# A change to a kernel

A Trainium2 kernel in raw Bass. Each change is traced through the code before it is run; then its result is given, and at the end why.

## The inputs

From the reference program:

~~~python
kernel_name = 'mk_cond_seq_d1_seqx_r4_d685b3'
~~~

The reference program's inputs, by name, type and shape:

~~~text
x: float32 [8, 256, 288]
cond_1152: float32 [8, 288]
L0_cond_w_mod: float32 [288, 1728]
L0_cond_b_mod: float32 [1728]
L0_cond_w_qkv: float32 [288, 864]
L0_cond_b_qkv: float32 [864]
L0_cond_g_q: float32 [18]
L0_cond_g_k: float32 [18]
L0_cond_w_proj: float32 [288, 288]
L0_cond_b_proj: float32 [288]
L0_cond_w1: float32 [288, 1152]
L0_cond_b1: float32 [1152]
L0_cond_w2: float32 [1152, 288]
L0_cond_b2: float32 [288]
~~~

## The kernel

This version passes the check below. Parts that the changes do not touch are left out, as marked.

~~~python
from contextlib import ExitStack
import concourse.bass as bass
from concourse import mybir
F32 = mybir.dt.float32
F32R = mybir.dt.float32r
I32 = mybir.dt.int32
ACT = mybir.ActivationFunctionType
ALU = mybir.AluOpType
AX = mybir.AxisListType
P = 128
SEQS, SEQ, H = 8, 256, 288
NH = 16
HD = H // NH
MLP = 4 * H
TILES = SEQ // P
UNITS = NH // 2
GROUPS = NH // 4
FT = MLP // P
MU = (FT + 1) // 2
TAIL = H - 2 * P
TAIL3 = 3 * TAIL
STACK = TAIL3 + 2
ZW = 2 * P + TAIL3
OW = ZW + 2 * P
KM = H // 3
HALF = 64
SHIFT = 3 * HD
SROWS = SHIFT + 1
VW = 32
NMOD = 6 * H
EPS = 1e-6
SCORE_BOUND = 60.0
RSQRT_MAGIC = float(0x5F3759DF)
RSQRT_STEPS_V = 10
RSQRT_STEPS = 12
W_QKV, W_PROJ, W_1 = 0, 3 * H, 4 * H
W_ALL = 4 * H + MLP
QK = 2 * H
def dit_block(nc, x, condT, w_mod, b_mod, w_qkv, b_qkv, g_q, g_k, w_proj, b_proj, w1, b1, w2, b2,
# ... lines 40 to 42 left out
    with ExitStack() as ctx:
        def sb(name, shape, dt=F32):
            return ctx.enter_context(nc.sbuf_tensor(name, shape, dt))
        def sem(name):
            return ctx.enter_context(nc.semaphore(name))
# ... lines 48 to 57 left out
        def carve(start, *shape):
            size = shape[0] * shape[1]
            return arena[:, start:start + size].rearrange("p (u n) -> p u n", u=shape[0]), start + size
        at = 0
        prob, at = carve(at, 4, 4 * SEQ)
        o_norm, at = carve(at, TILES, H)
        xv_mlp, at = carve(at, 3, SEQ)
        attn, at = carve(at, GROUPS, SEQ)
        assert at <= 3 * W_ALL
        at = 3 * W_ALL
        squares, at = carve(at, 2, QK)
        qk_norm, at = carve(at, 2, QK)
        q_gained, at = carve(at, 2, H)
        hidden, at = carve(at, 2, 2 * SEQ)
        assert at <= 3 * W_ALL + 3 * NMOD
        at = 3 * W_ALL + 3 * NMOD
# ... lines 74 to 80 left out
        z = sb("z", [P, TILES, ZW])
        xv_qkv = sb("xv_qkv", [P, 3, SEQ])
        gate2 = sb("gate2", [P, H])
        xs_hi = [sb(f"xs_hi_{n}", [P, 2, SEQ], F32R) for n in ("qkv", "mlp")]
        xs_lo = [sb(f"xs_lo_{n}", [P, 2, SEQ], F32R) for n in ("qkv", "mlp")]
        xs_tail = [sb(f"xs_tail_{n}", [STACK, SEQ], F32R) for n in ("qkv", "mlp")]
        o_split = sb("o_split", [P, TILES, OW], F32R)
        o_stack = sb("o_stack", [P, TILES, 4 * P], F32R)
        o_tail = sb("o_tail", [STACK, SEQ], F32R)
        qk_stack = sb("qk_stack", [P, TILES, 2, NH, HALF], F32R)
        qT = sb("qT", [P, UNITS, SEQ], F32R)
        kT = sb("kT", [P, UNITS, SEQ], F32R)
        v_ext = sb("v_ext", [P, TILES, NH, VW])
        hid_hi = sb("hid_hi", [P, 2, 2 * SEQ], F32R)
        hid_lo = sb("hid_lo", [P, 2, 2 * SEQ], F32R)
        ident = sb("ident", [P, P])
        ident_r = sb("ident_r", [P, P], F32R)
# ... lines 98 to 106 left out
        gain = sb("gain", [P, HD])
        bound = sb("bound", [P, 1])
        flag = sb("flag", [P, 1], I32)
        minus_half = sb("minus_half", [P, 2 * NH])
        three_halves = sb("three_halves", [P, 2 * NH])
        table_in = sb("table_in", [P, 1])
        table_out = sb("table_out", [P, 1])
        ln_stats = sb("ln_stats", [P, TILES, 6])
        ln_mv = sb("ln_mv", [P, TILES, 2])
        ln_var = sb("ln_var", [P, TILES])
        ln_rstd = sb("ln_rstd", [P, TILES])
        qk_sum = sb("qk_sum", [P, 2 * NH])
        qk_var = sb("qk_var", [P, TILES, 2 * NH])
        half_v, qk_half = sb("half_v", [P, 2 * NH]), sb("qk_half", [P, 2 * NH])
        square_v, qk_square = sb("square_v", [P, 2 * NH]), sb("qk_square", [P, 2 * NH])
        qk_rstd = sb("qk_rstd", [P, TILES, 2 * NH])
        o_recip = sb("o_recip", [P, NH])
        neg_max = sb("neg_max", [P, TILES, NH])
        shiftT = sb("shiftT", [NH, SEQ])
        psum = ctx.enter_context(nc.psum_tensor("psum", [P, 8, 512], F32))
        hidden_bank = (2, 5)
        def score_bank(u):
            return 4 if u == 1 else 0 if u >= 2 and u % 2 == 0 else 2
        ln_bank = (6, 3)
        s_const = sem("constants_made")
        s_ident0, s_ident = sem("identity_zeroed"), sem("identity_ready")
        s_cond, s_g = sem("cond_loaded"), sem("gains_loaded")
        s_modraw, s_qkvraw, s_projraw, s_w1raw, s_w2raw = (sem(f"{n}_loaded") for n in ("w_mod", "w_qkv", "w_proj", "w1", "w2"))
        s_setup, s_bias0 = sem("vector_setup_step"), sem("bias_rows_zeroed")
        s_centred, s_low = sem("w_qkv_centred"), sem("full_tiles_low_halves")
        s_qkvhi, s_projhi, s_w1hi, s_w2hi = (sem(f"{n}_rounded") for n in ("w_qkv", "w_proj", "w1", "w2"))
        s_wqkv, s_wproj, s_w1, s_w2 = (sem(f"{n}_split") for n in ("w_qkv", "w_proj", "w1", "w2"))
        s_tanh, s_silu = sem("tanh_done"), sem("silu_ready")
        s_modmm, s_gatemm = sem("mod_products_done"), sem("gate_products_done")
        s_mod, s_gate, s_stored = sem("mod_columns_ready"), sem("gate_rows_ready"), sem("gate_rows_stored")
        s_gain, s_flag = sem("gain_ready"), sem("flag_ready")
        s_x, s_xres, s_g1, s_g2 = sem("x_loaded"), sem("x_res_loaded"), sem("gate1_loaded"), sem("gate2_loaded")
        both = ("qkv", "mlp")
        s_stats = [sem(f"ln_stats_{n}") for n in both]
        s_aggr = [sem(f"ln_aggregated_{n}") for n in both]
        s_var = [sem(f"ln_variance_{n}") for n in both]
        s_rstd = [sem(f"ln_rstd_{n}") for n in both]
        s_z = [sem(f"z_ready_{n}") for n in both]
        s_modc = [sem(f"mod_copied_{n}") for n in both]
        s_zT = [sem(f"z_transposed_{n}") for n in both]
        s_xv = [sem(f"x_modulated_{n}") for n in both]
        s_xs = [sem(f"x_split_{n}") for n in both]
        s_qkv = sem("qkv_done")
        s_sq, s_v = sem("squares_done"), sem("v_read")
        s_qsum, s_qvar, s_qrstd = sem("square_sums_done"), sem("qk_variance"), sem("qk_rstd_ready")
        s_newton_v, s_newton = sem("vector_newton_step"), sem("pool_newton_step")
        s_qkn, s_qg = sem("qk_normalised"), sem("q_gained_ready")
        s_qround, s_stack = sem("qk_rounded"), sem("qk_stack_ready")
        s_st, s_stq, s_stk = sem("stack_tile_done"), sem("q_stack_transposed"), sem("k_stack_transposed")
        s_qT, s_kT = sem("qT_written"), sem("kT_written")
        s_score, s_exp = sem("scores_done"), sem("exp_done")
        s_pv, s_attn = sem("attn_group_done"), sem("attn_group_read")
        s_oT, s_recip, s_on = sem("attn_transposed"), sem("row_sums_inverted"), sem("o_normalised")
        s_oround, s_os = sem("o_rounded"), sem("o_split_ready")
        s_oback, s_ostack = sem("o_transposed"), sem("o_stack_written")
        s_proj, s_pg, s_x2 = sem("proj_done"), sem("proj_gated"), sem("x2_ready")
        s_x2c = sem("x2_handed_on")
        s_up, s_gelu = sem("mlp_up_done"), sem("gelu_done")
        s_hs, s_down = sem("hidden_split"), sem("mlp_down_done")
        s_yg, s_y, s_out = sem("mlp_gated"), sem("y_ready"), sem("y_stored")
        s_ms, s_mx = sem("shift_scores_done"), sem("shift_maxima_done")
        s_mT, s_mc, s_md = sem("maxima_transposed"), sem("maxima_copied"), sem("shift_rows_written")
        block = ctx.enter_context(nc.Block())
        def passes(engine, body):
            body(0, True, False, False)
            body(1, True, True, False)
            with engine.Fori(2, SEQS - 1) as p:
                body(p, True, True, True)
            body(SEQS - 1, False, True, True)
        def dense(pe, dst, hi, lo, tail, cols, act_moves):
            terms = [(hi(0), w_hi[:, 0, cols]), (hi(1), w_hi[:, 1, cols]),
                     (hi(0), w_lo[:, 0, cols]), (hi(1), w_lo[:, 1, cols]),
                     (lo(0), w_hi[:, 0, cols]), (lo(1), w_hi[:, 1, cols]),
                     (tail, w_tail[:, cols])]
            for n, (a, w) in enumerate(terms):
                lhsT, rhs = (w, a) if act_moves else (a, w)
                last = nc.tensor.matmul(dst, lhsT, rhs, start=(n == 0), stop=(n == len(terms) - 1))
            return last
        @block.sync
        def _(sp):
            def row(v):
                return v.rearrange("(o n) -> o n", o=1)
# ... lines 194 to 214 left out
            for s in (s_wproj, s_w1, s_w2):
                sp.wait_ge(s, 1)
            def body(p, more, prev, older):
                with sp.If(needs_shift > 0):
                    sp.wait_ge(s_mc, p + 1)
# ... lines 220 to 231 left out
                sp.dma_start(gate1[:, 0, :], gate_scratch[bass.ds(p, 1), 0:H].broadcast_to((P, H))).then_inc(s_g1, 16)
                if prev:
                    load_gate2(p - 1)
            def load_gate2(m):
                sp.wait_ge(s_yg, m * TILES)
                sp.dma_start(gate2[:, :], gate_scratch[bass.ds(m, 1), H:2 * H].broadcast_to((P, H))).then_inc(s_g2, 16)
            def store(m):
                sp.wait_ge(s_y, m * TILES + TILES)
                sp.dma_start(out_seqs[m], y[:, :, :]).then_inc(s_out, 16)
            passes(sp, body)
            store(SEQS - 2)
            load_gate2(SEQS - 1)
            store(SEQS - 1)
            sp.wait_ge(s_out, 16 * SEQS)
        @block.gpsimd
        def _(pool):
            nc.gpsimd.memset(ident[:, :], 0.0).then_inc(s_ident0, 1)
            nc.gpsimd.memset(three_halves[:, :], 1.5)
            nc.gpsimd.memset(minus_half[:, :], -0.5).then_inc(s_const, 1)
            pool.wait_ge(s_ident0, 1)
            nc.gpsimd.affine_select(out=ident[:, :], in_=ident[:, :], compare_op=ALU.not_equal, fill=1.0, base=0,
                                    pattern=[[-1, P]], channel_multiplier=1).then_inc(s_ident, 1)
            def power(s_in, s_result, dst, src, n):
                pool.wait_ge(s_in, n)
                nc.gpsimd.tensor_tensor(dst, src, minus_half[:, 0:src.shape[1]], ALU.pow).then_inc(s_result, 1)
            def ln_power(which, n):
                power(s_var[which], s_rstd[which], ln_rstd[:, :], ln_var[:, :], n + 1)
            def copy_mod(which, n):
                pool.wait_ge(s_mod, 1)
                pool.wait_ge(s_xv[which], 3 * n)
                nc.gpsimd.tensor_copy(mod_cur[which][:, :, :], mod_all[:, 2 * which:2 * which + 2, :, n]).then_inc(s_modc[which], 1)
            def qk_rsqrt(q):
                steps = q * RSQRT_STEPS
                var, r = qk_var[:, 1, :], qk_rstd[:, 1, :]
                pool.wait_ge(s_qvar, q * TILES + 2)
                pool.wait_ge(s_qkn, q * TILES)
                nc.gpsimd.tensor_tensor(qk_half[:, :], var, minus_half[:, :], ALU.mult)
                nc.gpsimd.tensor_scalar(r.bitcast(I32), var.bitcast(I32), -0.5, RSQRT_MAGIC, ALU.mult, ALU.add).then_inc(s_newton, 1)
                for i in range(3):
                    pool.wait_ge(s_newton, steps + 4 * i + 1)
                    nc.gpsimd.tensor_tensor(qk_square[:, :], r, r, ALU.mult).then_inc(s_newton, 1)
                    pool.wait_ge(s_newton, steps + 4 * i + 2)
                    nc.gpsimd.tensor_tensor(qk_square[:, :], qk_square[:, :], qk_half[:, :], ALU.mult).then_inc(s_newton, 1)
                    pool.wait_ge(s_newton, steps + 4 * i + 3)
                    nc.gpsimd.tensor_tensor(qk_square[:, :], qk_square[:, :], three_halves[:, :], ALU.add).then_inc(s_newton, 1)
                    pool.wait_ge(s_newton, steps + 4 * i + 4)
                    last = nc.gpsimd.tensor_tensor(r, r, qk_square[:, :], ALU.mult)
                    if i < 2:
                        last.then_inc(s_newton, 1)
                last.then_inc(s_qrstd, 1)
            def qk_gain(q, t):
                n = q * TILES + t
                pool.wait_ge(s_qkn, n + 1)
                nc.gpsimd.tensor_tensor(
                    q_gained[:, t, :].rearrange("p (h d) -> p h d", d=HD),
                    qk_norm[:, t, 0:H].rearrange("p (h d) -> p h d", d=HD),
                    gain[:, :].rearrange("p (o d) -> p o d", o=1).broadcast_to((P, NH, HD)), ALU.mult).then_inc(s_qg, 1)
            def split_low(i, c, n, s_hi, s_split):
                cols, low = slice(c, c + n), slice(2 * TAIL, STACK)
                pool.wait_ge(s_hi, 1)
                nc.gpsimd.tensor_tensor(w_lo[:, :, cols], raw_w[:, 0:2, cols], w_hi[:, :, cols], ALU.subtract).then_inc(s_low, 1)
                pool.wait_ge(s_low, i + 1)
                nc.gpsimd.tensor_tensor(w_tail[low, cols], raw_w[low, 2, cols], w_tail[low, cols], ALU.subtract).then_inc(s_split, 1)
            pool.wait_ge(s_const, 2)
            ln_power(0, 0)
            split_low(0, W_PROJ, H, s_projhi, s_wproj)
            pool.wait_ge(s_wproj, 1)
            split_low(1, W_1, MLP, s_w1hi, s_w1)
            pool.wait_ge(s_w1, 1)
            pool.wait_ge(s_gain, 1)
            for t in range(TILES):
                if t == 1:
                    qk_rsqrt(0)
                qk_gain(0, t)
            def body(p, more, prev, older):
                if more:
                    ln_power(0, p + 1)
                    copy_mod(0, p + 1)
                    qk_gain(p + 1, 0)
                    qk_rsqrt(p + 1)
                    qk_gain(p + 1, 1)
                ln_power(1, p)
                copy_mod(1, p)
            passes(pool, body)
        @block.tensor
        def _(pe):
            pe.wait_ge(s_silu, 1)
            pe.wait_ge(s_modraw, 32)
            def mod_product(dst, lhs, rhs):
                for k in range(3):
                    rows = KM + (k == 2)
                    last = nc.tensor.matmul(dst, lhs(k, rows), rhs(k, rows), start=(k == 0), stop=(k == 2))
                return last
            for i, kind in enumerate((0, 1, 3, 4)):
                for j in range(3):
                    parts = [(0, P, j * P)] if j < 2 else [(r * TAIL, TAIL, 2 * P) for r in range(3)]
                    for row0, m, col0 in parts:
                        at = (3 * i + j) * SEQS
                        last = mod_product(psum[row0:row0 + m, 7, at:at + SEQS],
                                           lambda k, rows: raw_mod[0:rows, k, kind * H + col0:kind * H + col0 + m],
                                           lambda k, rows: silu[0:rows, k, :])
            last.then_inc(s_modmm, 1)
            def ln_transpose(which, n, j):
                pe.wait_ge(s_z[which], n + 1)
                rows = P if j < 2 else TAIL3
                for t in range(TILES):
                    last = nc.tensor.transpose(psum[0:rows, ln_bank[which] + j % 2, t * P:(t + 1) * P],
                                               z[:, t, j * P:j * P + rows], ident[:, :])
                last.then_inc(s_zT[which], 1)
            def qkv(q, t, parts=range(3)):
                pe.wait_ge(s_xs[0], 3 * q + 3)
                tok = slice(t * P, (t + 1) * P)
                for c in parts:
                    last = dense(pe, psum[:, 3 * t + c, 0:H], lambda k: xs_hi[0][:, k, tok],
                                 lambda k: xs_lo[0][:, k, tok], xs_tail[0][:, tok],
                                 slice(W_QKV + c * H, W_QKV + (c + 1) * H), False)
                if parts[-1] == 2:
                    last.then_inc(s_qkv, 1)
            def stack_transpose(q, n):
                i, t = n // TILES, n % TILES
                pe.wait_ge(s_stack, q * TILES + t + 1)
                for c, s_done, s_read in ((0, s_stq, s_qT), (1, s_stk, s_kT)):
                    if n > 0:
                        pe.wait_ge(s_read, 4 * q + n)
                    for k in range(4):
                        u = 4 * i + k
                        last = nc.tensor.matmul(
                            psum[:, 6 + c, k * P:(k + 1) * P],
                            qk_stack[:, t, c, 2 * u:2 * u + 2, :].rearrange("p h r -> p (h r)"),
                            ident_r[:, :], start=True, stop=True)
                    last.then_inc(s_done, 1)
            def scores(p, u):
# ... lines 364 to 366 left out
                if u >= 3:
                    pe.wait_ge(s_exp, UNITS * p + (u - 1 if u >= 4 else 1))
                two = score_bank(u)
                for kt in range(TILES):
                    for j in range(2):
                        rows = slice(HALF * j, HALF * j + SROWS)
                        last = nc.tensor.matmul(psum[:, two + j, kt * SEQ:(kt + 1) * SEQ],
                                                kT[rows, u, kt * P:(kt + 1) * P], qT[rows, u, :],
                                                start=True, stop=True)
                last.then_inc(s_score, 1)
            def values(p, g):
                pe.wait_ge(s_exp, UNITS * p + 2 * g + 2)
                if g >= 2:
                    pe.wait_ge(s_attn, GROUPS * p + g - 1)
                for kt in range(TILES):
                    for c in range(4):
                        u, j = 2 * g + c // 2, c % 2
                        last = nc.tensor.matmul(
                            psum[32 * c:32 * c + 32, 4 + g % 2, 0:SEQ], v_ext[:, kt, 4 * g + c, :],
                            prob[:, u % 4, j * 2 * SEQ + kt * SEQ:j * 2 * SEQ + (kt + 1) * SEQ],
                            start=(kt == 0), stop=(kt == TILES - 1))
                last.then_inc(s_pv, 1)
            def o_back(p, t):
                pe.wait_ge(s_os, p * TILES + t + 1)
                if t == 0:
                    pe.wait_ge(s_on, p * TILES + TILES)
                else:
                    pe.wait_ge(s_ostack, 4 * p + 2 * t)
                for i, c in enumerate((0, P, ZW, ZW + P)):
                    nc.tensor.matmul(psum[:, 6, i * P:(i + 1) * P], o_split[:, t, c:c + P], ident_r[:, :],
                                     start=True, stop=True)
                nc.tensor.matmul(psum[0:TAIL3, 7, 0:P], o_split[:, t, 2 * P:ZW], ident_r[:, :],
                                 start=True, stop=True).then_inc(s_oback, 1)
            def project(p, t):
                pe.wait_ge(s_ostack, 4 * p + 4)
                dense(pe, psum[:, 6 + t, 0:H], lambda k: o_stack[:, t, k * P:(k + 1) * P],
                      lambda k: o_stack[:, t, (2 + k) * P:(3 + k) * P], o_tail[:, t * P:(t + 1) * P],
                      slice(W_PROJ, W_PROJ + H), False).then_inc(s_proj, 1)
            def unit_tiles(i):
                return range(2 * i, min(2 * i + 2, FT))
            def up(m, i):
                if i >= 2:
                    pe.wait_ge(s_gelu, MU * m + i - 1)
                for f in unit_tiles(i):
                    last = dense(pe, psum[:, hidden_bank[i % 2], (f % 2) * SEQ:(f % 2 + 1) * SEQ],
                                 lambda k: xs_hi[1][:, k, :], lambda k: xs_lo[1][:, k, :], xs_tail[1][:, :],
                                 slice(W_1 + f * P, W_1 + (f + 1) * P), True)
                last.then_inc(s_up, 1)
            def down(m, i):
                pe.wait_ge(s_hs, MU * m + i + 1)
                for t in range(TILES):
                    if i == 0:
                        nc.tensor.matmul(psum[:, t, 0:H], ones_r[:, :], b2_rows[:, :], start=True, stop=False)
                    for f in unit_tiles(i):
                        tok = slice((f % 2) * SEQ + t * P, (f % 2) * SEQ + (t + 1) * P)
                        for n, (a, w) in enumerate(((hid_hi, w2_hi), (hid_hi, w2_lo), (hid_lo, w2_hi))):
                            last = nc.tensor.matmul(psum[:, t, 0:H], a[:, i % 2, tok], w[:, f, :],
                                                    start=False, stop=(f == FT - 1 and n == 2))
                last.then_inc(s_down, 1)
            def mlp(m, qk_read, behind, whole=False):
                pe.wait_ge(s_xs[1], 3 * m + 3)
                up(m, 0)
                up(m, 1)
                if qk_read is not None:
                    pe.wait_ge(s_qkn, qk_read)
                for i in range(MU - 1):
                    down(m, i)
                    if i + 2 < MU:
                        up(m, i + 2)
                    behind(i)
                if whole:
                    down(m, MU - 1)
            pe.wait_ge(s_mod, 1)
            pe.wait_ge(s_ident, 1)
            ln_transpose(0, 0, 0)
            ln_transpose(0, 0, 1)
            pe.wait_ge(s_xv[0], 1)
            ln_transpose(0, 0, 2)
            for i, kind in enumerate((2, 5)):
                last = mod_product(psum[0:SEQS, 4 + i, 0:H], lambda k, rows: silu[0:rows, k, :],
                                   lambda k, rows: raw_mod[0:rows, k, kind * H:(kind + 1) * H])
            last.then_inc(s_gatemm, 1)
            pe.wait_ge(s_wqkv, 1)
            qkv(0, 0)
            pe.wait_ge(s_gate, 1)
            qkv(0, 1)
            pe.wait_ge(s_xv[0], 3)
            pe.wait_ge(s_const, 2)
            for n in range(3):
                stack_transpose(0, n)
            pe.wait_ge(s_flag, 1)
            needs_shift = pe.value_load(flag[0:1, 0:1], min_val=0, max_val=1)
            def body(p, more, prev, older):
                pe.wait_ge(s_v, p * TILES + TILES)
                pe.wait_ge(s_qkn, p * TILES + TILES)
                if prev:
                    pe.wait_ge(s_xv[1], 3 * p)
                if older:
                    pe.wait_ge(s_gelu, (p - 1) * MU)
                def finish():
                    if older:
                        down(p - 2, MU - 1)
                with pe.If(needs_shift > 0):
                    finish()
                    stack_transpose(p, 3)
                    if older:
                        pe.wait_ge(s_yg, (p - 1) * TILES)
                    pe.wait_ge(s_qT, 4 * p + 4)
                    pe.wait_ge(s_kT, 4 * p + 4)
                    for n in range(TILES * GROUPS):
                        t, g = n // GROUPS, n % GROUPS
                        if n >= 2:
                            pe.wait_ge(s_mx, TILES * GROUPS * p + n - 1)
                        for c in range(4):
                            u, j = 2 * g + c // 2, c % 2
                            rows = slice(HALF * j, HALF * j + SHIFT)
                            last = nc.tensor.matmul(psum[:, 2 * (n % 2) + j, (c // 2) * SEQ:(c // 2 + 1) * SEQ],
                                                    qT[rows, u, t * P:(t + 1) * P], kT[rows, u, :],
                                                    start=True, stop=True)
                        last.then_inc(s_ms, 1)
                    pe.wait_ge(s_mx, TILES * GROUPS * (p + 1))
                    for t in range(TILES):
                        last = nc.tensor.transpose(psum[0:NH, 4, t * P:(t + 1) * P], neg_max[:, t, :], ident[:, :])
                    last.then_inc(s_mT, 1)
                    pe.wait_ge(s_md, 32 * (p + 1))
# ... lines 492 to 500 left out
                for g in range(GROUPS):
# ... lines 502 to 504 left out
                    if more and g == 1:
                        ln_transpose(0, p + 1, 0)
                        ln_transpose(0, p + 1, 1)
                    if more and g == 2:
                        pe.wait_ge(s_xv[0], 3 * p + 4)
                        ln_transpose(0, p + 1, 2)
                    values(p, g)
                if more:
                    pe.wait_ge(s_xv[0], 3 * p + 6)
                pe.wait_ge(s_attn, GROUPS * p + GROUPS)
                for t in range(TILES):
                    for g in range(GROUPS):
                        last = nc.tensor.transpose(psum[:, 6 + t, g * P:(g + 1) * P],
                                                   attn[:, g, t * P:(t + 1) * P], ident[:, :])
                    last.then_inc(s_oT, 1)
                if more:
                    pe.wait_ge(s_exp, UNITS * p + UNITS)
                    qkv(p + 1, 0)
                if not prev:
                    pe.wait_ge(s_wproj, 1)
                o_back(p, 0)
                if more:
                    qkv(p + 1, 1, range(2))
                o_back(p, 1)
                if more:
                    qkv(p + 1, 1, range(2, 3))
                project(p, 0)
                project(p, 1)
                if more and prev:
                    pe.wait_ge(s_v, (p + 1) * TILES + TILES)
                def behind(i):
                    if more and i >= 1:
                        if i == 1:
                            pe.wait_ge(s_pg, (p + 1) * TILES)
                        stack_transpose(p + 1, i - 1)
                    if i == 2:
                        if more:
                            pe.wait_ge(s_qkn, (p + 1) * TILES + TILES)
                        ln_transpose(1, p, 0)
                        ln_transpose(1, p, 1)
                    if i == 3:
                        pe.wait_ge(s_xv[1], 3 * p + 1)
                        ln_transpose(1, p, 2)
                if prev:
                    mlp(p - 1, (p + 1) * TILES + 1 if more else None, behind)
                else:
                    for i in range(MU - 1):
                        behind(i)
                if not prev:
                    pe.wait_ge(s_w1, 1)
                    pe.wait_ge(s_w2, 1)
            passes(pe, body)
            down(SEQS - 2, MU - 1)
            pe.wait_ge(s_yg, (SEQS - 1) * TILES)
            mlp(SEQS - 1, None, lambda i: None, whole=True)
        @block.scalar
        def _(act):
            act.wait_ge(s_cond, 16)
            nc.scalar.activation(cond_tanh[:, :, :], cond[:, :, :], ACT.Tanh, scale=0.5).then_inc(s_tanh, 1)
            def modulate(which, n, j):
                xv = (xv_qkv, xv_mlp)[which]
                rows = P if j < 2 else TAIL3
                act.wait_ge(s_zT[which], 3 * n + j + 1)
                act.wait_ge(s_modc[which], n + 1)
                act.wait_ge(s_xs[which], 3 * n)
                if which == 0:
                    act.wait_ge(s_qkv, TILES * n)
                else:
                    act.wait_ge(s_up, MU * n)
                high = xs_hi[which][:, j, :] if j < 2 else xs_tail[which][0:TAIL3, :]
                for dst in (xv[0:rows, j, :], high):
                    last = nc.scalar.activation(dst, psum[0:rows, ln_bank[which] + j % 2, 0:SEQ], ACT.Identity,
                                                bias=mod_cur[which][0:rows, 0, j:j + 1],
                                                scale=mod_cur[which][0:rows, 1, j:j + 1])
                last.then_inc(s_xv[which], 1)
            def qkv_read(q, t):
                act.wait_ge(s_qkv, q * TILES + t + 1)
                act.wait_ge(s_qsum, q * TILES)
                nc.scalar.activation(squares[:, t, :].rearrange("p (c n) -> p c n", c=2),
                                     psum[:, 3 * t:3 * t + 2, 0:H], ACT.Square).then_inc(s_sq, 1)
                act.wait_ge(s_pv, q * GROUPS)
                nc.scalar.activation(v_ext[:, t, :, 0:HD], psum[:, 3 * t + 2, 0:H].rearrange("p (h d) -> p h d", d=HD),
                                     ACT.Copy).then_inc(s_v, 1)
            def qk_high(q, t):
                n = q * TILES + t
                act.wait_ge(s_qkn, n + 1)
                act.wait_ge(s_stk, 4 * q)
                for c, src, places in ((1, qk_norm[:, t, H:QK], slice(0, 2)), (0, q_gained[:, t, :], slice(0, 3, 2))):
                    if c == 0:
                        act.wait_ge(s_qg, n + 1)
                    nc.scalar.activation(qk_stack[:, t, c, :, 0:SHIFT].rearrange("p h (r d) -> p h r d", r=3)[:, :, places, :],
                                         src.rearrange("p (h o d) -> p h o d", o=1, d=HD).broadcast_to((P, NH, 2, HD)),
                                         ACT.Copy).then_inc(s_qround, 1)
            def q_read(q, n):
                i, t = n // TILES, n % TILES
                act.wait_ge(s_stq, 4 * q + n + 1)
                act.wait_ge(s_score, UNITS * q)
                nc.scalar.activation(qT[:, 4 * i:4 * i + 4, t * P:(t + 1) * P],
                                     psum[:, 6, :].rearrange("p (u n) -> p u n", u=4), ACT.Copy).then_inc(s_qT, 1)
            def load_table(function):
                nc.scalar.activation(table_out[:, :], table_in[:, :], function)
            def exp(p, u):
                act.wait_ge(s_score, UNITS * p + u + 1)
                act.wait_ge(s_pv, GROUPS * p + u // 2 - 1 if u >= 4 else GROUPS * p)
                nc.scalar.activation(prob[:, u % 4, :].rearrange("p (c n) -> p c n", c=2),
                                     psum[:, score_bank(u):score_bank(u) + 2, :], ACT.Exp).then_inc(s_exp, 1)
            def o_read(p, t):
                act.wait_ge(s_oback, p * TILES + t + 1)
                act.wait_ge(s_proj, p * TILES)
                nc.scalar.activation(o_stack[:, t, :], psum[:, 6, :], ACT.Copy).then_inc(s_ostack, 1)
                nc.scalar.activation(o_tail[0:TAIL3, t * P:(t + 1) * P], psum[0:TAIL3, 7, 0:P], ACT.Copy).then_inc(s_ostack, 1)
            def gelu(m, i):
                n = SEQ * len(range(2 * i, min(2 * i + 2, FT)))
                act.wait_ge(s_up, MU * m + i + 1)
                act.wait_ge(s_hs, MU * m + i - 1 if i >= 2 else MU * m)
                act.wait_ge(s_down, MU * m + i - 1 if i >= 2 else MU * m)
                for dst in (hidden, hid_hi):
                    last = nc.scalar.activation(dst[:, i % 2, 0:n], psum[:, hidden_bank[i % 2], 0:n], ACT.Gelu_apprx_tanh)
                last.then_inc(s_gelu, 1)
            def round_weights(c, n, s_raw, s_hi):
                cols = slice(c, c + n)
                act.wait_ge(s_raw, 96)
                nc.scalar.activation(w_hi[:, :, cols], raw_w[:, 0:2, cols], ACT.Copy)
                nc.scalar.activation(w_tail[0:TAIL3 + 1, cols], raw_w[0:TAIL3 + 1, 2, cols], ACT.Copy).then_inc(s_hi, 1)
# ... lines 629 to 633 left out
            for j in range(3):
                modulate(0, 0, j)
            act.wait_ge(s_w2raw, 48)
            act.wait_ge(s_const, 2)
# ... lines 638 to 645 left out
            for s in (s_wproj, s_w1, s_w2):
                act.wait_ge(s, 1)
            def body(p, more, prev, older):
                for u in range(UNITS):
                    exp(p, u)
# ... lines 651 to 654 left out
                if more:
                    qkv_read(p + 1, 1)
                if prev:
                    load_table(ACT.Gelu_apprx_tanh)
                    gelu(p - 1, 0)
                if more:
                    qk_high(p + 1, 0)
                if prev:
                    gelu(p - 1, 1)
                if more:
                    qk_high(p + 1, 1)
                for i in range(2, MU):
                    if prev:
                        gelu(p - 1, i)
                    if more and i > 2:
                        q_read(p + 1, i - 3)
                modulate(1, p, 0)
                modulate(1, p, 1)
                if more:
                    q_read(p + 1, 2)
                load_table(ACT.Exp)
            passes(act, body)
            for i in range(MU):
                gelu(SEQS - 1, i)
        @block.vector
        def _(dve):
            done = 0
            def step(ins):
                nonlocal done
                done += 1
                ins.then_inc(s_setup, 1)
            def layernorm(which, n, src):
                for t in range(TILES):
                    last = nc.vector.bn_stats(ln_stats[:, t, :], src[:, t, :])
                last.then_inc(s_stats[which], 1)
                dve.wait_ge(s_gain, 1)
                dve.wait_ge(s_stats[which], n + 1)
                for t in range(TILES):
                    last = nc.vector.bn_aggr(ln_mv[:, t, :], ln_stats[:, t, :])
                last.then_inc(s_aggr[which], 1)
                dve.wait_ge(s_aggr[which], n + 1)
                nc.vector.tensor_scalar_add(ln_var[:, :], ln_mv[:, :, 1], EPS).then_inc(s_var[which], 1)
            def normalise(which, n, src):
                dve.wait_ge(s_rstd[which], n + 1)
                for t in range(TILES):
                    args = (ln_mv[:, t, 0:1], ln_rstd[:, t:t + 1], ALU.subtract, ALU.mult)
                    nc.vector.tensor_scalar(z[:, t, 0:H], src[:, t, :], *args)
                    last = nc.vector.tensor_scalar(
                        z[:, t, H:ZW].rearrange("p (r n) -> p r n", r=2),
                        src[:, t, 2 * P:H].rearrange("p (o n) -> p o n", o=1).broadcast_to((P, 2, TAIL)), *args)
                last.then_inc(s_z[which], 1)
            def modulate(which, n, j):
                xv, mod = (xv_qkv, xv_mlp)[which], mod_cur[which]
                rows = P if j < 2 else TAIL3
                dve.wait_ge(s_modc[which], n + 1)
                dve.wait_ge(s_zT[which], 3 * n + j + 1)
                dve.wait_ge(s_xs[which], 3 * n)
                if which == 0:
                    dve.wait_ge(s_qkv, TILES * n)
                else:
                    dve.wait_ge(s_up, MU * n)
                high = xs_hi[which][:, j, :] if j < 2 else xs_tail[which][0:TAIL3, :]
                for dst in (xv[0:rows, j, :], high):
                    last = nc.vector.tensor_scalar(dst, psum[0:rows, ln_bank[which] + j % 2, 0:SEQ],
                                                   mod[0:rows, 1, j:j + 1], mod[0:rows, 0, j:j + 1], ALU.mult, ALU.add)
                last.then_inc(s_xv[which], 1)
            def split_x(which, n, j):
                xv, hi, lo, tail = (xv_qkv, xv_mlp)[which], xs_hi[which], xs_lo[which], xs_tail[which]
                dve.wait_ge(s_xv[which], 3 * n + j + 1)
                if j < 2:
                    nc.vector.tensor_tensor(lo[:, j, :], xv[:, j, :], hi[:, j, :], ALU.subtract).then_inc(s_xs[which], 1)
                else:
                    low = slice(TAIL, 2 * TAIL)
                    nc.vector.tensor_tensor(tail[low, :], xv[low, 2, :], tail[low, :], ALU.subtract).then_inc(s_xs[which], 1)
            def heads(ap):
                return ap.rearrange("p (h d) -> p h d", d=HD)
            def qk_variance(q, t):
                n = q * TILES + t
                dve.wait_ge(s_qvar, n)
                dve.wait_ge(s_sq, n + 1)
                nc.vector.tensor_reduce(qk_sum[:, :], heads(squares[:, t, :]), AX.X, ALU.add).then_inc(s_qsum, 1)
                dve.wait_ge(s_qsum, n + 1)
                dve.wait_ge(s_qrstd, q)
                nc.vector.tensor_scalar(qk_var[:, t, :], qk_sum[:, :], 1.0 / HD, EPS, ALU.mult, ALU.add).then_inc(s_qvar, 1)
            def qk_rsqrt(q):
                var, r = qk_var[:, 0, :], qk_rstd[:, 0, :]
                dve.wait_ge(s_qvar, q * TILES + 1)
                nc.vector.tensor_scalar(r.bitcast(I32), var.bitcast(I32), -0.5, RSQRT_MAGIC, ALU.mult, ALU.add)
                nc.vector.tensor_scalar(half_v[:, :], var, -0.5, None, ALU.mult).then_inc(s_newton_v, 1)
                for i in range(3):
                    steps = q * RSQRT_STEPS_V + 3 * i
                    dve.wait_ge(s_newton_v, steps + 1)
                    nc.vector.tensor_tensor(square_v[:, :], r, r, ALU.mult).then_inc(s_newton_v, 1)
                    dve.wait_ge(s_newton_v, steps + 2)
                    nc.vector.tensor_tensor(square_v[:, :], square_v[:, :], half_v[:, :], ALU.mult).then_inc(s_newton_v, 1)
                    dve.wait_ge(s_newton_v, steps + 3)
                    nc.vector.scalar_tensor_tensor(r, square_v[:, :], 1.5, r, ALU.add, ALU.mult).then_inc(s_newton_v, 1)
            def qk_normalise(q, t):
                n = q * TILES + t
                if t == 0:
                    dve.wait_ge(s_newton_v, (q + 1) * RSQRT_STEPS_V)
                else:
                    dve.wait_ge(s_qrstd, q + 1)
                dve.wait_ge(s_stack, n - t)
                for c, s_done in ((1, None), (0, s_qkn)):
                    last = nc.vector.tensor_tensor(
                        heads(qk_norm[:, t, c * H:(c + 1) * H]), heads(psum[:, 3 * t + c, 0:H]),
                        qk_rstd[:, t, c * NH:(c + 1) * NH].rearrange("p (h o) -> p h o", o=1).broadcast_to((P, NH, HD)), ALU.mult)
                last.then_inc(s_qkn, 1)
            def qk_low(q, t):
                n = q * TILES + t
                dve.wait_ge(s_qround, 2 * n + 2)
                for c, low_at in ((1, 2 * HD), (0, HD)):
                    src = heads(qk_norm[:, t, H:QK] if c else q_gained[:, t, :])
                    last = nc.vector.tensor_tensor(qk_stack[:, t, c, :, low_at:low_at + HD], src,
                                                   qk_stack[:, t, c, :, 0:HD], ALU.subtract)
                last.then_inc(s_stack, 1)
            def k_read(q, n):
                i, t = n // TILES, n % TILES
                dve.wait_ge(s_stk, 4 * q + n + 1)
                dve.wait_ge(s_score, UNITS * q)
                nc.vector.tensor_copy(kT[:, 4 * i:4 * i + 4, t * P:(t + 1) * P],
                                      psum[:, 7, :].rearrange("p (u n) -> p u n", u=4)).then_inc(s_kT, 1)
            def last_read(q):
                dve.wait_ge(s_stq, 4 * q + 4)
                dve.wait_ge(s_score, UNITS * q)
                nc.vector.tensor_copy(qT[:, 4:8, P:2 * P], psum[:, 6, :].rearrange("p (u n) -> p u n", u=4)).then_inc(s_qT, 1)
                k_read(q, 3)
            def hand_on(m):
                dve.wait_ge(s_x2, m * TILES + TILES)
                dve.wait_ge(s_y, m * TILES)
                nc.vector.tensor_copy(x2_prev, x2).then_inc(s_x2c, 1)
            def attn_read(p, g):
                dve.wait_ge(s_pv, GROUPS * p + g + 1)
                dve.wait_ge(s_oT, p * TILES)
                nc.vector.tensor_copy(attn[:, g, :], psum[:, 4 + g % 2, 0:SEQ]).then_inc(s_attn, 1)
            def o_normalise(p, t):
                n = p * TILES + t
                of_head = psum[:, 6 + t, :].rearrange("p (h d) -> p h d", d=VW)
                dve.wait_ge(s_oT, n + 1)
                nc.vector.reciprocal(o_recip[:, :], of_head[:, :, HD]).then_inc(s_recip, 1)
                dve.wait_ge(s_recip, n + 1)
                nc.vector.tensor_tensor(heads(o_norm[:, t, :]), of_head[:, :, 0:HD],
                                        o_recip[:, :].rearrange("p (h o) -> p h o", o=1).broadcast_to((P, NH, HD)),
                                        ALU.mult).then_inc(s_on, 1)
            def o_split_tile(p, t):
                n = p * TILES + t
                dve.wait_ge(s_on, n + 1)
                dve.wait_ge(s_oback, p * TILES)
                nc.vector.tensor_copy(o_split[:, t, 0:H], o_norm[:, t, :])
                nc.vector.tensor_copy(o_split[:, t, H + TAIL:ZW], o_norm[:, t, 2 * P:H]).then_inc(s_oround, 1)
                dve.wait_ge(s_oround, n + 1)
                nc.vector.tensor_tensor(o_split[:, t, ZW:OW], o_norm[:, t, 0:2 * P], o_split[:, t, 0:2 * P], ALU.subtract)
                nc.vector.tensor_tensor(o_split[:, t, H:H + TAIL], o_norm[:, t, 2 * P:H], o_split[:, t, 2 * P:H],
                                        ALU.subtract).then_inc(s_os, 1)
            def residual(p, t):
                n = p * TILES + t
                dve.wait_ge(s_proj, n + 1)
                dve.wait_ge(s_g1, 16 * (p + 1))
                dve.wait_ge(s_x2c, p)
                nc.vector.tensor_tensor(x2[:, t, :], psum[:, 6 + t, 0:H], gate1[:, 0, :], ALU.mult).then_inc(s_pg, 1)
                dve.wait_ge(s_pg, n + 1)
                dve.wait_ge(s_xres, 16 * (p + 1))
                nc.vector.tensor_tensor(x2[:, t, :], x2[:, t, :], x_res[:, t, :], ALU.add).then_inc(s_x2, 1)
            def split_hidden(m, i):
                n = SEQ * len(range(2 * i, min(2 * i + 2, FT)))
                dve.wait_ge(s_gelu, MU * m + i + 1)
                dve.wait_ge(s_down, MU * m + i - 1 if i >= 2 else MU * m)
                nc.vector.tensor_tensor(hid_lo[:, i % 2, 0:n], hidden[:, i % 2, 0:n], hid_hi[:, i % 2, 0:n],
                                        ALU.subtract).then_inc(s_hs, 1)
            def output(m):
                dve.wait_ge(s_down, MU * m + MU)
                dve.wait_ge(s_g2, 16 * (m + 1))
                dve.wait_ge(s_x2c, m + 1)
                dve.wait_ge(s_out, 16 * m)
                for t in range(TILES):
                    nc.vector.tensor_tensor(y[:, t, :], psum[:, t, 0:H], gate2[:, :], ALU.mult).then_inc(s_yg, 1)
                    dve.wait_ge(s_yg, m * TILES + t + 1)
                    nc.vector.tensor_tensor(y[:, t, :], y[:, t, :], x2_prev[:, t, :], ALU.add).then_inc(s_y, 1)
# ... lines 834 to 911 left out
            def body(p, more, prev, older):
                if older:
                    output(p - 2)
                last_read(p)
                if prev:
                    hand_on(p - 1)
                with dve.If(needs_shift > 0):
# ... lines 919 to 927 left out
                    dve.wait_ge(s_md, 32 * p)
                    nc.vector.tensor_copy(shiftT[:, :], psum[0:NH, 4, 0:SEQ]).then_inc(s_mc, 1)
                if more:
                    dve.wait_ge(s_x, 16 * (p + 2))
# ... lines 932 to 936 left out
                if more:
                    modulate(0, p + 1, 0)
                    modulate(0, p + 1, 1)
                    split_x(0, p + 1, 0)
                    split_x(0, p + 1, 1)
                attn_read(p, 2)
                if more:
                    modulate(0, p + 1, 2)
                    split_x(0, p + 1, 2)
                attn_read(p, 3)
# ... lines 947 to 955 left out
                residual(p, 1)
                if prev:
                    split_hidden(p - 1, 0)
                if more:
                    qk_low(p + 1, 0)
                    qk_normalise(p + 1, 1)
                if prev:
                    split_hidden(p - 1, 1)
                dve.wait_ge(s_x2, p * TILES + TILES)
                layernorm(1, p, x2)
                if prev:
                    split_hidden(p - 1, 2)
                if more:
                    qk_low(p + 1, 1)
                    dve.wait_ge(s_zT[0], 3 * (p + 2))
                else:
                    dve.wait_ge(s_zT[0], 3 * (p + 1))
                normalise(1, p, x2)
                for i in (3, 4):
                    if prev:
                        split_hidden(p - 1, i)
                    if more:
                        k_read(p + 1, i - 3)
                if prev:
                    dve.wait_ge(s_up, MU * p)
                split_x(1, p, 0)
                split_x(1, p, 1)
                if more:
                    k_read(p + 1, 2)
                modulate(1, p, 2)
                split_x(1, p, 2)
            passes(dve, body)
            output(SEQS - 2)
            hand_on(SEQS - 1)
            for i in range(MU):
                split_hidden(SEQS - 1, i)
            output(SEQS - 1)
def kernel(x, cond_1152, L0_cond_w_mod, L0_cond_b_mod, L0_cond_w_qkv, L0_cond_b_qkv, L0_cond_g_q, L0_cond_g_k,
           L0_cond_w_proj, L0_cond_b_proj, L0_cond_w1, L0_cond_b1, L0_cond_w2, L0_cond_b2):
    import numpy as np
    from concourse import bacc
    from concourse.bass_utils import run_bass_kernel_spmd
    arrays = {"x": x, "condT": np.asarray(cond_1152).T, "w_mod": L0_cond_w_mod, "b_mod": L0_cond_b_mod,
              "w_qkv": L0_cond_w_qkv, "b_qkv": L0_cond_b_qkv, "g_q": L0_cond_g_q, "g_k": L0_cond_g_k,
              "w_proj": L0_cond_w_proj, "b_proj": L0_cond_b_proj, "w1": L0_cond_w1, "b1": L0_cond_b1,
              "w2": L0_cond_w2, "b2": L0_cond_b2}
    nc = bacc.Bacc("TRN2", target_bir_lowering=False, num_devices=1)
    feeds, args = {}, []
    for name, a in arrays.items():
        a = np.ascontiguousarray(a)
        feeds[f"in_{name}"] = a
        args.append(nc.dram_tensor(f"in_{name}", a.shape, mybir.dt.from_np(a.dtype), kind="ExternalInput").ap())
    args.append(nc.dram_tensor("gate_scratch", (SEQS, 2 * H), F32, kind="Internal").ap())
    args.append(nc.dram_tensor("out_0", x.shape, F32, kind="ExternalOutput").ap())
# ... lines 1010 to 1013 left out
~~~

## The check

Each version is built for the chip and then run in the instruction-level simulator with its race detector on. The run must end, and the outputs must be finite and agree with the reference within bounds. A version can fail by a data race, a semaphore race, a deadlock, NaN or inf, wrong values, a read of memory that it has not written, or a refusal by the build. The simulator fills memory that was never written with NaN and refuses most reads of bytes that still belong to an earlier tile.

## Change 1, to the kernel above

~~~diff
--- before.py
+++ after.py
@@ -127,7 +127,7 @@
         hidden_bank = (2, 5)
         def score_bank(u):
             return 4 if u == 1 else 0 if u >= 2 and u % 2 == 0 else 2
-        ln_bank = (6, 3)
+        ln_bank = ((6, 7, 6), (4, 5, 3))
         s_const = sem("constants_made")
         s_ident0, s_ident = sem("identity_zeroed"), sem("identity_ready")
         s_cond, s_g = sem("cond_loaded"), sem("gains_loaded")
@@ -335,7 +335,7 @@
                 pe.wait_ge(s_z[which], n + 1)
                 rows = P if j < 2 else TAIL3
                 for t in range(TILES):
-                    last = nc.tensor.transpose(psum[0:rows, ln_bank[which] + j % 2, t * P:(t + 1) * P],
+                    last = nc.tensor.transpose(psum[0:rows, ln_bank[which][j], t * P:(t + 1) * P],
                                                z[:, t, j * P:j * P + rows], ident[:, :])
                 last.then_inc(s_zT[which], 1)
             def qkv(q, t, parts=range(3)):
@@ -540,11 +540,11 @@
                     if i == 2:
                         if more:
                             pe.wait_ge(s_qkn, (p + 1) * TILES + TILES)
-                        ln_transpose(1, p, 0)
-                        ln_transpose(1, p, 1)
-                    if i == 3:
-                        pe.wait_ge(s_xv[1], 3 * p + 1)
-                        ln_transpose(1, p, 2)
+                            pe.wait_ge(s_v, (p + 1) * TILES + TILES)
+                        if prev:
+                            pe.wait_ge(s_gelu, MU * (p - 1) + 4)
+                        for j in range(3):
+                            ln_transpose(1, p, j)
                 if prev:
                     mlp(p - 1, (p + 1) * TILES + 1 if more else None, behind)
                 else:
@@ -573,7 +573,7 @@
                     act.wait_ge(s_up, MU * n)
                 high = xs_hi[which][:, j, :] if j < 2 else xs_tail[which][0:TAIL3, :]
                 for dst in (xv[0:rows, j, :], high):
-                    last = nc.scalar.activation(dst, psum[0:rows, ln_bank[which] + j % 2, 0:SEQ], ACT.Identity,
+                    last = nc.scalar.activation(dst, psum[0:rows, ln_bank[which][j], 0:SEQ], ACT.Identity,
                                                 bias=mod_cur[which][0:rows, 0, j:j + 1],
                                                 scale=mod_cur[which][0:rows, 1, j:j + 1])
                 last.then_inc(s_xv[which], 1)
@@ -715,7 +715,7 @@
                     dve.wait_ge(s_up, MU * n)
                 high = xs_hi[which][:, j, :] if j < 2 else xs_tail[which][0:TAIL3, :]
                 for dst in (xv[0:rows, j, :], high):
-                    last = nc.vector.tensor_scalar(dst, psum[0:rows, ln_bank[which] + j % 2, 0:SEQ],
+                    last = nc.vector.tensor_scalar(dst, psum[0:rows, ln_bank[which][j], 0:SEQ],
                                                    mod[0:rows, 1, j:j + 1], mod[0:rows, 0, j:j + 1], ALU.mult, ALU.add)
                 last.then_inc(s_xv[which], 1)
             def split_x(which, n, j):
@@ -978,11 +978,11 @@
                         k_read(p + 1, i - 3)
                 if prev:
                     dve.wait_ge(s_up, MU * p)
+                modulate(1, p, 2)
                 split_x(1, p, 0)
                 split_x(1, p, 1)
                 if more:
                     k_read(p + 1, 2)
-                modulate(1, p, 2)
                 split_x(1, p, 2)
             passes(dve, body)
             output(SEQS - 2)
~~~

### Trace

1. The diff, in order.
 - `ln_bank`: for `which` 0 the banks are 6, 7, 6 (the old `6 + j % 2` gives the same). For `which` 1 they go from 3, 4, 3 to 4, 5, 3.
 - `ln_transpose`: the PSUM index becomes `ln_bank[which][j]`.
 - `behind`: at i == 2 waits on `s_v` and on `s_gelu >= MU*(p-1)+4` are added, and all three transposes go out together. The i == 3 block goes, with its wait `s_xv[1] >= 3*p+1`.
 - ACT `modulate` and DVE `modulate`: the same index change.
 - DVE `body`: `modulate(1, p, 2)` moves ahead of `split_x(1, p, 0)`, `split_x(1, p, 1)` and `k_read(p + 1, 2)`.

2. Constants: H = 288, MLP = 1152, FT = 9, MU = 5. One LN bank holds [P, 256] fp32, 1 KiB of the 2 KiB bank. The three `which` 1 banks are now distinct, so j = 2 no longer needs j = 0 to be read first. Removing `s_xv[1] >= 3*p+1` therefore leaves no overwrite on bank 3. The operands stay fp32 transposes into PSUM, read by ACT and DVE with one PSUM tensor input, which is legal.

3. Is bank 5 free when j = 1 is written? `hidden_bank = (2, 5)` puts `up(m, 1)` and `up(m, 3)` there. In `mlp(p-1)`, trip i = 1 issues `up(m, 3)`, trip 2 issues `up(m, 4)` into bank 2, and then `behind(2)` runs. The last reader of bank 5 is `gelu(p-1, 3)`, whose increment brings `s_gelu` to 5*(p-1)+4, exactly the new wait. For p = 1 that is 4; for p = 7 it is 34. The order is closed by the semaphore of the reading instruction.

4. Are banks 3, 4 and 5 free of the QKV results? `qkv(p+1, 1)` writes 3, 4 and 5. Banks 3 and 4 are read for squares by ACT before its V read on the same queue, and by `qk_normalise`. Bank 5 is read for `v_ext`. `behind(2)` waits for `s_qkn >= (p+1)*2+2` and `s_v >= (p+1)*2+2`. At p = 0 both values are 4, which `qkv_read(1, 1)` and `qk_normalise(1, 1)` reach. With `more` false no such product exists, and `s_attn` at 4p+4 has already covered the attention readers of banks 4 and 5.

5. Are the new banks read before their next writers? The next PE body opens with `pe.wait_ge(s_xv[1], 3 * p)`, which for pass p+1 means 3p+3, all three modulations. Scores into 2/3 and 4/5 come later. The final `mlp(SEQS-1)` waits for `s_xs[1] >= 24`. Meanwhile `down` writes banks 0 and 1, `up(m, 4)` bank 2, and stack transposes 6 and 7: no bank shared with ACT on 4 or 5, or DVE on 3.

6. Can the new PE wait deadlock? `gelu(p-1, 3)` needs `s_up` from trip 1, `s_hs >= 5m+2` from `split_hidden(m, 1)`, and `s_down >= 5m+2` from trip 1. None depends on `behind(2)`. With `more`, `stack_transpose(p+1, 1)` already needs `q_read(p+1, 0)`, which ACT issues after `gelu(p-1, 3)`. DVE reaches `modulate(1, p, 2)` after `normalise`, and that instruction needs `s_zT[1] >= 3p+3`, supplied by the PE without any `s_xv[1]` wait. No cycle is found.

7. What does the DVE move do to `s_xv[1]`? ACT issues `modulate(1, p, 0)` and `modulate(1, p, 1)`, each ending in `last.then_inc(s_xv[which], 1)`. DVE's `modulate(1, p, 2)` ends with an increment of the same semaphore. In the earlier order DVE first passed `split_x` waits for 3p+1 and 3p+2, so both ACT increments preceded its own; the count named the tile.

8. Now run p = 0. `s_xv[1]` is 0. PE sends tiles 0, 1, 2 and `s_zT[1]` becomes 3. ACT may start j = 0 at 1; DVE may start j = 2 at 3. DVE's waits in `modulate` are `s_modc`, `s_zT`, `s_xs` and `s_up`, none of which follows ACT's modulation. Two increments from unordered engines are then pending. `split_x(1, 0, 0)` waits for `s_xv[1] >= 1`: DVE's own increment meets it with ACT's j = 0 unfinished. `split_x(1, 0, 1)` waits for 2: j = 0 plus j = 2 meets it without j = 1.

9. Does any other line order them? For p = 3 the values are 9 before, and waits 10, 11, 12. DVE has passed `split_hidden(2, 4)`, so `gelu(2, 4)` is complete, and `k_read(4, 1)`, which needs `s_stk`. But ACT modulates after `gelu(2, 4)` and `q_read(4, 1)`, so nothing DVE has seen implies that a modulation finished. At p = 7 only the `more` parts vanish and waits 22 and 23 are equally ambiguous. The engines are independent instruction streams with only semaphores between them, as the Trainium skill's architecture overview states, so FIFO order on DVE orders nothing on ACT.

10. What follows in memory? `split_x` reads `xv_mlp[:, j]` and `xs_hi[1][:, j]`, written by ACT. With the wait met by the wrong increment these reads are unordered with the writes, a data race behind the semaphore one. `split_x(1, p, 2)` waits for 3p+3, so it alone is sound. Values in a lucky schedule would be right, since ACT can start first.

11. Check the sibling `s_xv[0]`: ACT makes the first three increments during setup, and DVE makes the later ones alone in its body order; the printed hunks leave that unchanged. `s_qT` also mixes ACT and DVE, but `last_read` waits for `s_stq >= 4q+4`, whose transpose needed the three ACT increments. Only `s_xv[1]` loses its order.

12. Weighing: the bank changes and PE waits close. The root fault, present on every schedule as an ambiguity, is that waits 3p+1 and 3p+2 on `s_xv[1]` can be met by increments of either engine. The race on `xv_mlp` and `xs_hi[1]` is its consequence and the second candidate. The forecast is a semaphore race at the first pass that reaches `split_x(1, 0, 0)`.

Verdict before the run: it fails with a semaphore race (chance of passing: 5 in 100).

### Result

The version failed with a semaphore race.

~~~text
SemaphoreRace: DVE (I-3266) waits for semaphore $150 x_modulated_mlp >= 1, which can be met by Activation (I-2537) (incremented it to 1) and also by DVE (I-3264) (incremented it to 3): on hardware the wait may pass after either.
~~~

## Trying a fix

Steps 7 and 8 found this fault. DVE's wait on $150 `x_modulated_mlp` for 1 can be met by Activation I-2537 (to 1) or by DVE's own I-3264 (to 3). A repair must order both Activation increments before DVE's; one wait does so.

~~~diff
--- before.py
+++ after.py
@@ -979,4 +979,5 @@
                 if prev:
                     dve.wait_ge(s_up, MU * p)
+                dve.wait_ge(s_xv[1], 3 * p + 2)
                 modulate(1, p, 2)
                 split_x(1, p, 0)
~~~

Before DVE's increment of pass p, only the two ACT increments can bring `s_xv[1]` to `3 * p + 2`. The later waits for `3 * p + 1` and `3 * p + 2` are then already met by completed ACT tiles. ACT's two modulations need the PE transposes and earlier reads, not the DVE tail, so no cycle appears. The new banks or a left-out user of banks 3 to 5 could still hide a second fault, but the printed waits cover them. Chance of passing: 90 in 100.

The patched version passed the check.

The pass confirms that with both ACT increments awaited first the check finds no fault; it was not run on a chip. The patch cures the race but adds more order than needed: `modulate(1, p, 2)` stays ahead of the splits, yet no longer overlaps ACT's two modulations. Ordering both Activation increments before DVE's is also not the only repair: a separate semaphore for DVE's increment, with the PE, Pool and DVE waits on `s_xv[1]` adapted, would keep that overlap. No run tested the bank hunks alone.

## Why change 1 failed

The rule behind the message: an increment that a wait does not count, but that can meet it in place of one that it counts, must be ordered after that wait or after the increments that the wait counts. DVE's increment was ordered after neither: it stood ahead of the waits for 3p+1 and 3p+2, and nothing put it after ACT's increments. Before the change DVE passed waits 3p+1 and 3p+2 ahead of its own increment, and PE's removed wait held tile 2 back until ACT's first. The Trainium skill's architecture overview says that engines run in parallel and synchronize only through semaphores, so a chip could let `split_x` read `xv_mlp` and `xs_hi[1]` before ACT writes them (not run).

The trace in hindsight. Steps 7 and 8 decided the case and hold: they name the wait and the pair of increments that the message reports. The ambiguity at 3p+2 and the data race of step 10 follow from the code; the message confirms neither. The patched version keeps the bank changes, the removed PE wait and the moved modulation, and its pass agrees with steps 3 to 6 in the simulator. Step 11 speaks of ACT setup and DVE body lines that are partly left out.

To carry over. When a change moves an engine's increment ahead of its own waits on a semaphore that another engine also increments, or removes a wait that held that increment back, check whether each wait's count can now be met without the producer whose data it guards.
